# Reordering the set-up phase: edge-list loads split over two queues, gather indices transposed and staged ahead of the segment-end work

A Trainium2 kernel in raw Bass, reviewed for correctness before it was run.

## The reference

~~~python
import numpy as np
import jax
import jax.numpy as jnp
def _softmax(x, axis=-1):
    return jax.nn.softmax(x, axis=axis)
def _gelu(x):
    return jax.nn.gelu(x, approximate=True)
def _silu(x):
    return jax.nn.silu(x)
def _sigmoid(x):
    return jax.nn.sigmoid(x)
def _layernorm(x, axis=-1, eps=1e-05):
    m = jnp.mean(x, axis=axis, keepdims=True)
    v = jnp.var(x, axis=axis, keepdims=True)
    return (x - m) / jnp.sqrt(v + eps)
def _scatter_add(tgt, idx, src, axis=0):
    return tgt.at[idx].add(src)
def _segment_sum(src, seg, n):
    return jax.ops.segment_sum(src, seg, n)
kernel_name = 'mk_gnn_preln_d1_gnn_r64_00b106'
def setup_inputs(seed: int=0):
    np.random.seed(seed)
    _w = jnp.asarray
    def _rec_inputs():
        import jax
        import jax.numpy as jnp
        _gk = jax.random.key(seed)
        x = -0.0003713 + 1 * jax.random.normal(jax.random.fold_in(_gk, 1), (100000, 128), jnp.float32)
        src = jax.random.randint(jax.random.fold_in(_gk, 2), (25000,), 0, 100000, jnp.int32)
        dst = jnp.minimum((100000 * jax.random.uniform(jax.random.fold_in(_gk, 3), (25000,)) ** 2.0).astype(jnp.int32), 99999)
        _o = jnp.argsort(dst, stable=True)
        src = src[_o]
        dst = dst[_o]
        return (x, src, dst)
    x, src, dst = _rec_inputs()
    def _L0_gnn_setup():
        import jax, jax.numpy as jnp
        import numpy as np
        N = 100000
        E = 15625
        D_IN = 128
        D_OUT = 128
        key = jax.random.key(seed)
        ks = jax.random.split(key, 6)
        ego_embedding = jax.random.normal(ks[0], (N, D_IN), dtype=jnp.float32)
        norm = jax.random.uniform(ks[1], (N, 1), dtype=jnp.float32)
        src = jax.random.randint(ks[2], (E,), 0, N, dtype=jnp.int32)
        dst = jax.random.randint(ks[3], (E,), 0, N, dtype=jnp.int32)
        s = 1.0 / np.sqrt(D_IN)
        W1 = jax.random.uniform(ks[4], (D_IN, D_OUT), dtype=jnp.float32, minval=-s, maxval=s)
        W2 = jax.random.uniform(ks[5], (D_IN, D_OUT), dtype=jnp.float32, minval=-s, maxval=s)
        return {'ego_embedding': ego_embedding, 'norm': norm, 'src': src, 'dst': dst, 'W1': W1, 'W2': W2}
    _L0_gnn_all = _L0_gnn_setup()
    _L0_gnn_in = {k: v for k, v in _L0_gnn_all.items() if k in ('W1', 'W2')}
    del _L0_gnn_all
    return {'x': x, 'src': src, 'dst': dst, 'L0_gnn_W1': _L0_gnn_in['W1'], 'L0_gnn_W2': _L0_gnn_in['W2']}
def reference(x, src, dst, L0_gnn_W1, L0_gnn_W2):
    import jax
    import jax.numpy as jnp
    def _L0_gnn_ref(ego_embedding, norm, src, dst, W1, W2):
        import jax, jax.numpy as jnp
        import numpy as np
        N = 100000
        E = 15625
        D_IN = 128
        D_OUT = 128
        h_src = ego_embedding[src]
        h_dst = ego_embedding[dst]
        msg = h_src @ W1 + h_src * h_dst @ W2
        msg = msg * (norm[src] * norm[dst])
        h_N = jax.ops.segment_sum(msg, dst, num_segments=N)
        h_N = h_N + ego_embedding @ W1
        h = jnp.where(h_N >= 0, h_N, 0.2 * h_N)
        nrm = jnp.sqrt(jnp.sum(h * h, axis=1, keepdims=True))
        h = h / jnp.maximum(nrm, 1e-12)
        return h
    deg = jnp.maximum(jax.ops.segment_sum(jnp.ones(dst.shape, jnp.float32), dst, num_segments=100000), 1.0)
    deg_isqrt = deg ** (-0.5)
    h = jnp.maximum(_layernorm(x, axis=-1), 0.0)
    x = x + _L0_gnn_ref(h, deg_isqrt[:, None], src, dst, L0_gnn_W1, L0_gnn_W2)
    return x
_drawn_inputs = setup_inputs
def setup_inputs(seed=0):
    import zlib
    import numpy as np
    out = dict(_drawn_inputs(seed))
    spreads = {}
    factors = {'L0_gnn_W2': 3.703}
    for name, (base, spread) in spreads.items():
        noise = np.random.default_rng([zlib.crc32(name.encode()), seed]).standard_normal(out[name].shape)
        drawn = base * np.exp(spread * noise) if base else spread * noise
        out[name] = jnp.asarray(drawn.astype(out[name].dtype))
    for name, factor in factors.items():
        out[name] = (out[name] * factor).astype(out[name].dtype)
    return out
~~~

## The kernel before

This version passed the check below.

Parts that the change does not touch are left out, as marked.

~~~python
from contextlib import ExitStack
import numpy as np
import concourse.bass as bass
from concourse import mybir
ALU = mybir.AluOpType
ACT = mybir.ActivationFunctionType
AX = mybir.AxisListType
F32 = mybir.dt.float32
F16 = mybir.dt.float16
BF16 = mybir.dt.bfloat16
I32 = mybir.dt.int32
P = 128
D = 128
EPS = 1e-5
NORM_MIN = 1e-12
SLOPE = 0.2
TD = 16
TE = 4
TS = TD + 2 * TE
NZ = 4
NQ = TD // 4
BUFS = 4
HS = 6
XBUFS = 12
UN = 12
# ... lines 26 to 34 left out
def gnn_preln_kernel(nc, x, src, dst, W1, W2, out):
    N = x.shape[0]
    E = src.shape[0]
    CH = P * TD
    STEPS = -(-N // CH)
    G = STEPS * TE
    assert G * P >= E and D == x.shape[1]
    LASTP = (N - (STEPS - 1) * CH) // TD
    assert (STEPS - 1) * CH + LASTP * TD == N
    Q = G // 2
    QW = 2 * P
    QF = E // QW
    QR = E - QF * QW
    assert QF == Q - 1 and 0 < QR < QW
    RW = G
    RL = E - (P - 1) * RW
    assert 0 < RL <= RW and 2 * (RW + 1) <= 512
    RX = RW + 1
    BEYOND = 1 << 17
    assert N < BEYOND
    PAD = float(1 << 20)
    AHEAD = 5
    LAG = AHEAD + 3
    STAGED = AHEAD + 2
    LOOPS = (STEPS - 1 - AHEAD) // UN
    srcd = nc.dram_tensor("src_rows", [Q, QW], F32).ap()
    nfd = nc.dram_tensor("same_segment", [Q, QW], BF16).ap()
    GP = G * P
    CW = 4 * P
    padded = nc.dram_tensor("padded_edges", [2, GP], I32).ap()
    sdst = nc.dram_tensor("sorted_dst", [GP + 2, 1], I32).ap()
    ssrc = nc.dram_tensor("sorted_src", [GP + 2, 1], I32).ap()
    flagd = nc.dram_tensor("late_flag", [1, 1], I32).ap()
    lated = nc.dram_tensor("edge_rows", [Q * P, 2 * D], F32).ap()
    with ExitStack() as ctx:
        def sb(name, shape, dt=F32):
            return ctx.enter_context(nc.sbuf_tensor(name, shape, dt))
        def sem(name):
            return ctx.enter_context(nc.semaphore(name))
# ... lines 74 to 120 left out
        junk2 = cjk[:].rearrange("p t w -> p (t w)")[:, 0:HS * D].rearrange("p (r f) -> p r f", r=HS)
        idx = sb("idx", [P, STEPS + LAG, 3, 2, 2], I32)
        idl = sb("idl", [P, Q, 2], I32)
        nd = sb("nd", [P, Q, 2])
        stage = sb("stage", [P, XBUFS, 3 * TE], I32)
        lstage = sb("lstage", [P, 2, 2], I32)
        nf16 = sb("nf16", [Q, QW], BF16)
        rowi = sb("rowi", [Q, 2], I32)
        lim = sb("lim", [Q, 1])
        endc = sb("endc", [Q, 7])
        flr = sb("flr", [Q, 1])
        fli = sb("fli", [1, 1], I32)
        ucol = sb("ucol", [Q, 1])
        umax = sb("umax", [1, 1])
        ufli = sb("ufli", [1, 1], I32)
        lrow = sb("lrow", [P, 2, 2 * D])
        nat = xo[0:Q, 1, 0:5 * QW].bitcast(I32).rearrange("q (a w) -> q a w", a=5)
        natf = xo[0:Q, 0, :].rearrange("q (a w) -> q a w", a=8)
        df, nf, nl, cloc, fsm, flf, onesq, ioq = (ye[0:Q, k // 2, k % 2 * QW:(k % 2 + 1) * QW] for k in range(8))
        rows = ybuf[0:1, 0, 0:9 * P].rearrange("o (r p) -> o r p", r=9)
        iotai = oe[:, 0, :, :].rearrange("p t f -> p (t f)")[:, 0:QW].bitcast(I32)
        fdp = xo[:, 1, 5 * QW:5 * QW + 2 * RW].bitcast(I32).rearrange("p (a w) -> p a w", a=2)
        fdd = xo[:, 1, 5 * QW + 2 * RW:5 * QW + 3 * RW].bitcast(I32)
        alike, change = agg[:, 0, 0:P], agg[:, 1, 0:P]
        masks = xin[:, 0, :].rearrange("p (k w) -> p k w", k=4)
        crow, crowf, cjunk, cio = (xin[:, 1, k * CW:(k + 1) * CW] for k in range(4))
        cioi = xin[:, 2, 0:CW].bitcast(I32)
        crowi = crow.bitcast(I32)
        place = xin[:, 2, CW:CW + 1].bitcast(I32)
        placek = xin[:, 2, CW + 1:CW + 5]
        tie = xin[:, 2, CW + 5:CW + 9]
        guardi = xin[0:1, 2, CW + 9:CW + 10].bitcast(I32)
        thr, dcf, cacc, rank = (xin[:, 2, 3 * P * 2 + k * G:3 * P * 2 + (k + 1) * G] for k in range(4))
        ecol = xin[:, 3, 0:3 * G].bitcast(I32).rearrange("p (g c) -> p g c", c=3)
        estage = xin[:, 3, 3 * G:3 * G + 6].bitcast(I32).rearrange("p (b c) -> p b c", b=2)
        pt = ctx.enter_context(nc.psum_tensor("pt", [P, 2, 512], F32))
        pu = ctx.enter_context(nc.psum_tensor("pu", [P, 2, 512], F32))
        pe_s = ctx.enter_context(nc.psum_tensor("pe_s", [P, 512], F32))
        pe_d = ctx.enter_context(nc.psum_tensor("pe_d", [P, 512], F32))
        acc = ctx.enter_context(nc.psum_tensor("acc", [P, 512], F32))
        pe_x = ctx.enter_context(nc.psum_tensor("pe_x", [P, 512], F32))
        pe_m = pe_s
        sums = acc[:, 0:BUFS * (TD + TE)].rearrange("p (b t) -> p b t", b=BUFS)
        turned = [pt[:, 0, :], pt[:, 1, :], pu[:, 0, :], pu[:, 1, :], pe_s[:]]
        s_filled = sem("s_filled")
        s_nat = sem("s_nat")
        s_w = sem("s_w")
        s_zero = sem("s_zero")
        s_ident = sem("s_ident")
        s_iota = sem("s_iota")
        s_const = sem("s_const")
        s_ch = sem("s_ch")
        s_endc = sem("s_endc")
        s_carryrow = sem("s_carryrow")
        s_late = sem("s_late")
        s_ends = sem("s_ends")
        s_carry = sem("s_carry")
        s_firstc = sem("s_firstc")
        s_firsts = sem("s_firsts")
        s_totalrow = sem("s_totalrow")
        s_totals = sem("s_totals")
        s_natf = sem("s_natf")
        s_turn = sem("s_turn")
        s_idx = sem("s_idx")
        s_nfd = sem("s_nfd")
        s_fd = sem("s_fd")
        s_ftab = sem("s_ftab")
        s_first = sem("s_first")
        s_firstrow = sem("s_firstrow")
        s_alike = sem("s_alike")
        s_early = sem("s_early")
        s_flag = sem("s_flag")
        s_unsorted = sem("s_unsorted")
        s_urow = sem("s_urow")
        s_uflag = sem("s_uflag")
        u_begin = sem("u_begin")
# ... lines 197 to 263 left out
        def has(i, d):
            return i is None or 0 <= i + d < STEPS
        def whole(n):
            return [(0, n // 16 * 16), (n // 16 * 16, n)] if n % 16 else [(0, n)]
        def chunk(t, s, i, d):
            if i is not None and i + d == STEPS - 1:
                return t[(STEPS - 1) * CH:N, :].rearrange("(p t) f -> p (t f)", t=TD), whole(LASTP)
            return t[bass.ds(s(d) * CH, CH), :].rearrange("(p t) f -> p (t f)", t=TD), whole(P)
        def more(i, d):
            return 16 * (len(whole(LASTP)) - 1) if i is not None and i + d == STEPS - 1 else 0
        def more_out(i, d):
            return 16 * (2 * len(whole(LASTP)) - 1) if i is not None and i + d == STEPS - 1 else 0
        block = ctx.enter_context(nc.Block())
        @block.sync
        def _(sp):
            sp.dma_start(w1[:], W1).then_inc(s_w, 16)
            sp.dma_start(w2[:], W2).then_inc(s_w, 16)
            sp.wait_ge(s_filled, 1)
            flat = lambda t, a, b, q: t[a:b].rearrange("(q w) -> q w", q=q)
            for row, shift in ((0, 0), (2, 1), (3, None)):
                rows_of = flat(src, 0, QF * QW, QF) if shift is None else flat(dst, shift, QF * QW + shift, QF)
                for lo, hi in whole(QF):
                    sp.dma_start(nat[lo:hi, row, :], rows_of[lo:hi]).then_inc(s_nat, 16)
            sp.dma_start(nat[1:QF, 1, :], flat(dst, QW - 1, QF * QW - 1, QF - 1)).then_inc(s_nat, 16)
            sp.dma_start(nat[0:1, 1, 1:QW], flat(dst, 0, QW - 1, 1)).then_inc(s_nat, 16)
            sp.dma_start(nat[QF:Q, 0, 0:QR], flat(dst, QF * QW, E, 1)).then_inc(s_nat, 16)
            sp.dma_start(nat[QF:Q, 1, 0:QR + 1], flat(dst, QF * QW - 1, E, 1)).then_inc(s_nat, 16)
            sp.dma_start(nat[QF:Q, 2, 0:QR - 1], flat(dst, QF * QW + 1, E, 1)).then_inc(s_nat, 16)
            sp.dma_start(nat[QF:Q, 3, 0:QR], flat(src, QF * QW, E, 1)).then_inc(s_nat, 16)
            for a, at in ((0, 0), (1, 1)):
                for lo, hi in ((0, 112), (112, P - 1)):
                    sp.dma_start(fdp[at + lo:at + hi, a, :], flat(dst, lo * RW, hi * RW, hi - lo)).then_inc(s_fd, 16)
            sp.dma_start(fdp[P - 1:P, 0, 0:RL], flat(dst, (P - 1) * RW, E, 1)).then_inc(s_fd, 16)
            sp.dma_start(fdp[0:1, 1, 0:RL], flat(dst, (P - 1) * RW, E, 1)).then_inc(s_fd, 16)
            sp.wait_ge(s_endc, 1)
            sp.dma_start(nfd, nf16[:]).then_inc(s_nfd, 16)
            sp.dma_start(srcd, natf[:, 0, :]).then_inc(s_nfd, 16)
            sp.wait_ge(s_nfd, 32)
            same_flat = nfd.rearrange("q w -> (q w)")
            src_flat = srcd.rearrange("q w -> (q w)")
            def load_srow(s, d):
                sp.dma_start(
                    srow[:, s.buf(d), :],
                    src_flat[bass.ds(s(d) * (TE * P), TE * P)].rearrange("(o w) -> o w", o=1).to_broadcast([P, TE * P]),
                ).then_inc(srow_loaded[s.buf(d)], 16)
            for i in range(3):
                load_srow(Step(0, 0), i)
            sp.wait_ge(s_late, 1)
            sp.dma_start(flagd, fli[:]).then_inc(s_flag, 16)
            def do(s, i):
                if has(i, 0):
                    if has(i, -4):
                        sp.wait_ge(f_done, s(-3))
                    src_rows, parts = chunk(x, s, i, 0)
                    for half, loaded in enumerate((x_loaded, x_loaded2)):
                        f = slice(half * TD * D // 2, (half + 1) * TD * D // 2)
                        for lo, hi in parts:
                            sp.dma_start(xin[lo:hi, s.buf(), f], src_rows[lo:hi, f]).then_inc(loaded[s.buf()], 16)
                    sp.dma_start(
                        same[:, s.buf(), :],
# ... lines 324 to 329 left out
                if i == STEPS + 3:
                    dst_rows, parts = chunk(out, s, i, -4)
                    for half, done in enumerate((half_done, last_done)):
                        f = slice(half * TD * D // 2, (half + 1) * TD * D // 2)
                        sp.wait_ge(done, 1)
                        for lo, hi in parts:
                            sp.dma_start(dst_rows[lo:hi, f], xo[lo:hi, s.buf(-4, 2), f]
                                         ).then_inc(out_stored[s.buf(-4)], 16)
                    sp.wait_ge(f_done, s(-3))
                elif has(i, -4):
                    sp.wait_ge(f_done, s(-3))
                    dst_rows, parts = chunk(out, s, i, -4)
                    for lo, hi in parts:
                        sp.dma_start(dst_rows[lo:hi], xo[lo:hi, s.buf(-4, 2), :]).then_inc(out_stored[s.buf(-4)], 16)
                if has(i, -4):
                    sp.dma_start(lated[bass.ds(s(-4) * (2 * P), 2 * P), :].rearrange("(h p) w -> p h w", h=2),
# ... lines 346 to 348 left out
            for b in range(BUFS):
                n = len(range(b, STEPS, BUFS))
                sp.wait_ge(out_stored[b], 16 * n + (more_out(STEPS - 1, 0) if b == (STEPS - 1) % BUFS else 0))
                sp.wait_ge(late_stored[b], 16 * n)
        @block.gpsimd
        def _(pool):
            pool.memset(idx[:], 0).then_inc(s_blank, 1)
            pool.memset(ident[:], 0.0).then_inc(s_zero, 1)
            pool.iota(iotai, pattern=[[1, QW]], base=0, channel_multiplier=0)
            pool.iota(rowi[:, 0:1], pattern=[[0, 1]], base=0, channel_multiplier=1).then_inc(s_iota, 1)
            pool.wait_ge(s_zero, 1)
# ... lines 360 to 363 left out
            with pool.If(unsorted > 0):
                pool.wait_ge(u_begin, 1)
                for a, row in enumerate((0, 3)):
                    pool.dma_start(padded[a].rearrange("(q w) -> q w", q=Q), nat[:, row, :]).then_inc(u_pad, 16)
                pool.iota(cioi, pattern=[[1, CW]], base=0, channel_multiplier=0)
                pool.iota(place, pattern=[[0, 1]], base=0, channel_multiplier=1)
# ... lines 370 to 380 left out
                def load_chunk(c):
                    pool.dma_start(crowi, padded[0, bass.ds(c * CW, CW)].rearrange("(o w) -> o w", o=1)
                                   .to_broadcast([P, CW])).then_inc(u_row, 16)
                load_chunk(0)
                with pool.Fori(1, GP // CW) as c:
# ... lines 386 to 447 left out
            def do(s, i):
                if i is None or i >= STAGED - AHEAD:
                    pool.wait_ge(staged, s(AHEAD - STAGED + 1))
                if has(i, AHEAD):
                    gather_rows(s, i, AHEAD)
                if has(i, -3):
# ... lines 454 to 460 left out
                    pool.sem_inc(p_scatter)
                    row = s.buf(AHEAD, XBUFS)
                    for k in range(TE):
                        scatter(oe[:, b, k, :], stage[:, row, 2 * TE + k:2 * TE + k + 1], scattered[b])
            steps(pool, do, STEPS + 2)
            pool.wait_ge(s_flag, 16)
            late = pool.value_load(flagd, min_val=0, max_val=1)
            for b in range(BUFS):
                n = len(range(b, STEPS, BUFS))
                pool.wait_ge(scattered[b], 16 * TE * n)
                pool.wait_ge(out_stored[b], 16 * n + (more_out(STEPS - 1, 0) if b == (STEPS - 1) % BUFS else 0))
                pool.wait_ge(late_stored[b], 16 * n)
            with pool.If(late > 0):
# ... lines 474 to 489 left out
                    put(half * 2 + 1, 1, half)
                    put(half * 2 + 2, 0, half + 1)
                put(Q - 1, 1, Q // 2 - 1, last=True)
                pool.wait_ge(late_put, 32 * Q)
            pool.nop()
        @block.vector
        def _(dve):
            link = [0]
            def chain(ins):
                link[0] += 1
                ins.then_inc(s_ch, 1)
                dve.wait_ge(s_ch, link[0])
            dve.memset(fdp[:, 0, :], BEYOND)
            dve.memset(fdp[:, 1, :], BEYOND)
            dve.memset(nat[:, 0, :], int(PAD))
            dve.memset(nat[:, 1:3, :], -1)
            dve.memset(nat[:, 3, :], 0).then_inc(s_filled, 1)
            dve.memset(eps[:], EPS)
            dve.memset(ones[:], 1.0)
            dve.memset(rows, 0.0)
            dve.memset(onesq, 1.0)
            dve.memset(guard[:], NORM_MIN * NORM_MIN)
            dve.memset(d2[:], 1.0)
            dve.memset(spread[:], 1.0 / D)
            dve.wait_ge(s_iota, 1)
            dve.tensor_scalar(ioq, iotai[0:Q, :], 1.0, None, ALU.add)
            chain(dve.tensor_scalar(rowi[:, 1:2], rowi[:, 0:1], 1, None, ALU.logical_shift_right))
            dve.tensor_scalar(lim[:], rowi[:, 1:2], float(CH), float(CH - 1), ALU.mult, ALU.add)
            dve.wait_ge(s_ident, 1)
            dve.tensor_scalar(nident[:], ident[:], -1.0, None, ALU.mult).then_inc(s_const, 1)
            dve.wait_ge(s_nat, 16 * (6 + 3 * len(whole(QF))))
            dve.scalar_tensor_tensor(flf, nat[:, 1, :], 0.0, nat[:, 0, :], ALU.add, ALU.is_gt, accum_out=ucol[:]
                                     ).then_inc(s_unsorted, 1)
            def local(chain):
                dve.tensor_copy(natf[:, 0, :], nat[:, 3, :])
                chain(dve.tensor_copy(df, nat[:, 0, :]))
                dve.tensor_scalar(natf[:, 1, :], df, float(N - 1), None, ALU.min)
                chain(dve.tensor_tensor(nf, nat[:, 0, :], nat[:, 1, :], ALU.is_equal))
                dve.tensor_tensor(nl, nat[:, 0, :], nat[:, 2, :], ALU.is_equal)
                dve.tensor_copy(nf16[:], nf)
                chain(dve.tensor_tensor_scan(cloc, nf, onesq, 0.0, ALU.mult, ALU.add))
                dve.tensor_copy(endc[:, 0:1], cloc[:, QW - 1:QW])
                dve.tensor_copy(endc[:, 2:3], nf[:, 0:1])
                dve.scalar_tensor_tensor(endc[:, 1:2], cloc[:, QW - 1:QW], float(QW), nf[:, 0:1],
                                         ALU.is_equal, ALU.mult)
                chain(dve.tensor_tensor(fsm, cloc, ioq, ALU.is_equal))
                chain(dve.tensor_scalar(flf, df, lim[:, 0:1], None, ALU.is_gt))
                chain(dve.tensor_tensor(natf[:, 7, :], flf, nl, ALU.max))
                chain(dve.scalar_tensor_tensor(natf[:, 3, :], natf[:, 7, :], PAD, df, ALU.mult, ALU.add))
                chain(dve.tensor_scalar(natf[:, 7, :], flf, -1.0, 1.0, ALU.mult, ALU.add))
                chain(dve.tensor_tensor(flf, natf[:, 7, :], nl, ALU.max))
                chain(dve.scalar_tensor_tensor(natf[:, 4, :], flf, PAD, df, ALU.mult, ALU.add))
                chain(dve.tensor_scalar(flf, natf[:, 4, :], float(N), None, ALU.is_lt))
                chain(dve.tensor_reduce(endc[:, 4:5], flf, AX.X, ALU.max))
            dve.wait_ge(s_unsorted, 1)
            local(chain)
            dve.wait_ge(s_urow, 1)
            chain(dve.tensor_reduce(umax[:], pe_x[0:1, 0:Q], AX.X, ALU.max))
            dve.tensor_scalar(ufli[:], umax[:], 1.0, None, ALU.min).then_inc(s_uflag, 1)
            dve.wait_ge(s_uflag, 1)
            unsorted = dve.value_load(ufli[:], min_val=0, max_val=1)
            with dve.If(unsorted > 0):
                ulink = [0]
                def uchain(ins, after=0):
                    ulink[0] += 1
                    ins.then_inc(u_ch, 1)
                    dve.wait_ge(u_ch, ulink[0] + after)
                dve.nop().then_inc(u_begin, 1)
# ... lines 558 to 560 left out
                for k in range(4):
                    last = dve.tensor_scalar(placek[:, k:k + 1], place, float(k * P), None, ALU.add)
                uchain(last)
                for k in range(4):
                    dve.tensor_scalar(masks[:, k, :], cio, placek[:, k:k + 1], None, ALU.is_lt)
                dve.memset(rank, 0.0)
                uchain(dve.tensor_copy(dcf, ecol[:, :, 1]))
                uchain(dve.tensor_scalar(thr, dcf, 0.5, None, ALU.add))
                before = ulink[0]
                each = 1 + G + 4 + 2
                with dve.Fori(0, GP // CW) as c:
                    dve.wait_ge(u_row, c * 16 + 16)
                    dve.wait_ge(u_ch, c * each + before)
                    dve.tensor_copy(crowf, crowi).then_inc(u_used, 1)
                    dve.wait_ge(u_used, c + 1)
                    dve.tensor_copy(thr[:, bass.ds(c * 4, 4)], dcf[:, bass.ds(c * 4, 4)]).then_inc(u_ch, 1)
                    with dve.Fori(0, G) as g:
                        dve.wait_ge(u_ch, c * each + g + (before + 1))
                        dve.tensor_scalar(cjunk, crowf, thr[:, bass.ds(g, 1)], None, ALU.is_lt, ALU.add,
                                          accum_out=cacc[:, bass.ds(g, 1)]).then_inc(u_ch, 1)
                    for k in range(4):
                        dve.wait_ge(u_ch, c * each + (before + 1 + G + k))
                        dve.scalar_tensor_tensor(cjunk, crowf, dcf[:, bass.ds(c * 4 + k, 1)], masks[:, k, :],
                                                 ALU.is_equal, ALU.mult, accum_out=tie[:, k:k + 1]).then_inc(u_ch, 1)
                    dve.wait_ge(u_ch, c * each + (before + 1 + G + 4))
                    dve.tensor_tensor(rank, rank, cacc, ALU.add).then_inc(u_ch, 1)
                    dve.wait_ge(u_ch, c * each + (before + 2 + G + 4))
                    dve.tensor_tensor(rank[:, bass.ds(c * 4, 4)], rank[:, bass.ds(c * 4, 4)], tie, ALU.add
                                      ).then_inc(u_ch, 1)
                dve.wait_ge(u_ch, GP // CW * each + before)
                dve.tensor_scalar(ecol[:, :, 0], rank, 1.0, None, ALU.add).then_inc(u_rank, 1)
                dve.wait_ge(u_rank, 1)
                dve.wait_ge(u_back, 112)
                local(lambda ins: uchain(ins, GP // CW * each))
            dve.tensor_copy(endc[:, 3:4], endc[:, 0:1]).then_inc(s_endc, 1)
            dve.wait_ge(s_turn, 1)
            dve.wait_ge(s_blank, 1)
            for a in range(3):
                for h in range(2):
                    row = LAG if a == 2 else 0
                    last = dve.tensor_copy(idx[:, row:row + STEPS, a, :, h],
                                           turned[a][:, h * P:h * P + Q].rearrange("p (b q) -> p b q", q=2))
            last.then_inc(s_idx, 1)
            dve.wait_ge(s_idx, 1)
            dve.tensor_copy(stage[:, 0:STAGED, :],
                            idx[:, 0:STAGED, :, :, :].rearrange("p o a q h -> p o (a q h)")).then_inc(s_staged, 1)
            dve.wait_ge(s_ends, 1)
            for k in range(3):
                dve.tensor_copy(rows[0:1, k, 0:Q], pe_s[0:1, k * P:k * P + Q])
            chain(dve.tensor_reduce(rows[0:1, 5, 0:1], pe_s[0:1, 3 * P:3 * P + Q], AX.X, ALU.max))
            dve.tensor_copy(fli[:], rows[0:1, 5, 0:1]).then_inc(s_late, 1)
            chain(dve.tensor_tensor_scan(rows[0:1, 3, 0:Q], rows[0:1, 1, 0:Q], rows[0:1, 0, 0:Q], 0.0,
                                         ALU.mult, ALU.add))
            dve.tensor_tensor(rows[0:1, 4, 1:Q], rows[0:1, 2, 1:Q], rows[0:1, 3, 0:Q - 1], ALU.mult).then_inc(s_carryrow, 1)
            dve.wait_ge(s_carry, 1)
            chain(dve.tensor_copy(flr[:], pe_d[0:Q, 0:1]))
            chain(dve.scalar_tensor_tensor(natf[:, 7, :], fsm, flr[:, 0:1], cloc, ALU.mult, ALU.add))
            chain(dve.tensor_scalar(fsm, nl, -1.0, 1.0, ALU.mult, ALU.add))
            chain(dve.tensor_tensor(flf, fsm, natf[:, 7, :], ALU.mult))
            chain(dve.tensor_tensor_scan(cloc[:, ::-1], nl[:, ::-1], flf[:, ::-1], 0.0, ALU.mult, ALU.add))
            dve.tensor_copy(endc[:, 5:6], cloc[:, 0:1])
            dve.tensor_scalar(endc[:, 6:7], cloc[:, 0:1], 0.0, None, ALU.is_equal).then_inc(s_firstc, 1)
            chain(dve.tensor_scalar(fsm, cloc, 0.0, None, ALU.is_equal))
            dve.wait_ge(s_firsts, 1)
            for k in range(2):
                last = dve.tensor_copy(rows[0:1, 6 + k, 0:Q], pe_s[0:1, k * P:k * P + Q])
            chain(last)
            dve.tensor_tensor_scan(rows[0:1, 8, Q - 1::-1], rows[0:1, 7, Q - 1::-1], rows[0:1, 6, Q - 1::-1], 0.0,
                                   ALU.mult, ALU.add).then_inc(s_totalrow, 1)
            dve.wait_ge(s_totals, 1)
            chain(dve.tensor_copy(flr[:], pe_d[0:Q, 0:1]))
            dve.scalar_tensor_tensor(natf[:, 7, :], fsm, flr[:, 0:1], cloc, ALU.mult, ALU.add
                                     ).then_inc(s_natf, 1)
            for h in range(2):
                dve.tensor_copy(idl[:, :, h], turned[3][:, h * P:h * P + Q])
                dve.tensor_scalar(s4[:, :, h], turned[0][:, h * P:h * P + Q], 0.25, None, ALU.mult)
            dve.wait_ge(s_turn, 2)
            for h in range(2):
                last = dve.tensor_scalar(nd[:, :, h], turned[4][:, h * P:h * P + Q], 1.0 / D, None, ALU.mult)
            last.then_inc(s_idx, 1)
            dve.wait_ge(s_fd, 16 * 6)
            chain(dve.tensor_scalar(fdp[:], fdp[:], BEYOND, None, ALU.min))
            chain(dve.tensor_copy(first[:], fdp[:, 0, 0:1]))
            chain(dve.memset(first[0:1, :], -1.0))
            dve.tensor_scalar(edge[:], first[:], -1.0, 0.5, ALU.mult, ALU.add).then_inc(s_first, 1)
            chain(dve.tensor_scalar(cjk[:, 0, :], fdp[:, 1, :], first[:, 0:1], None, ALU.is_equal, ALU.add, accum_out=fcarf[:]))
            dve.wait_ge(s_firstrow, 1)
            chain(dve.tensor_scalar(alike, pe_x[:, 0:P], first[:, 0:1], None, ALU.is_equal))
            dve.tensor_tensor(change[:, 1:P], alike[:, 1:P], alike[:, 0:P - 1], ALU.subtract)
            dve.tensor_tensor(change[:, 0:1], alike[:, 0:1], alike[:, P - 1:P], ALU.add).then_inc(s_alike, 1)
            chain(dve.tensor_scalar(fdp[0:1, 1, :], fdp[0:1, 1, :], -1, None, ALU.mult))
            chain(dve.tensor_tensor(fdd, fdp[:, 0, :], fdp[:, 1, :], ALU.subtract))
            dve.tensor_scalar(fdp[:, 0, :], fdd, 7, None, ALU.logical_shift_right)
            chain(dve.tensor_scalar(fdp[:, 1, :], fdd, 127, None, ALU.bitwise_and))
            dve.tensor_scalar(ftab[:, 0, 0:RW], fdp[:, 0, :], 16.0, None, ALU.mult)
            dve.tensor_scalar(ftab[:, 1, 0:RW], fdp[:, 1, :], 0.125, None, ALU.mult)
            dve.wait_ge(s_early, 1)
            dve.tensor_copy(ecars[:, 0:1], pe_x[:, P:P + 1])
# ... lines 659 to 733 left out
            def out_edges(s, first, last, done=None):
# ... lines 735 to 739 left out
                if done is not None:
                    row.then_inc(done, 1)
            def out_dense(s, first, last, done=None):
                b = s.buf(-2)
# ... lines 744 to 747 left out
                if done is not None:
                    row.then_inc(done, 1)
            def leaky_quarter(s, q):
                yq = ybuf[:, s.buf(-1), q * 512:(q + 1) * 512]
# ... lines 752 to 770 left out
            def do(s, i):
# ... lines 772 to 859 left out
                elif i == STEPS - 1:
                    out_edges(s, 0, TE)
                    out_dense(s, 0, TD, f_done)
                else:
                    if has(i, -2):
                        out_edges(s, 0, 2)
# ... lines 866 to 911 left out
                    dve.wait_ge(msg_done, s())
                    dve.scalar_tensor_tensor(ye[:, s.buf(-1), :], mb, SLOPE, mb, ALU.mult, ALU.max
                                             ).then_inc(ye_done, 1)
            steps(dve, do, STEPS + 1)
        @block.scalar
        def _(act):
            def row_signs(s, d, i=None):
                h = s.buf(d, 2)
                act.wait_ge(srow_loaded[s.buf(d)], s.dma(d))
                if i is None or i + d >= 2:
                    act.wait_ge(lk_done, s(d - 1) * 2)
                act.activation(ge[:, h, :], srow[:, s.buf(d), :], ACT.Sign, bias=edge[:, 0:1]).then_inc(ge_done, 1)
            act.wait_ge(s_first, 1)
            for d in range(3):
                row_signs(Step(0, 0), d, 0)
            act.wait_ge(d2_ready, 1)
            act.activation(dd[:], d2[:], ACT.Sqrt).then_inc(dd_ready, 1)
            def do(s, i):
                def relu_quarter(q):
                    act.wait_ge(t_done, s() * NQ + (q + 1))
                    if q >= 2 or has(i, -1):
                        act.wait_ge(m_done, s() * NQ + (q - 1))
                    act.activation(ct[:, q % 2, :], pt[:, q % 2, :], ACT.Relu).then_inc(t_evac, 1)
                def copy_quarter(q):
                    act.wait_ge(m_done, s() * NQ + (q + 1))
                    act.copy(ybuf[:, s.buf(), q * 512:(q + 1) * 512], pu[:, q % 2, :]).then_inc(u_evac, 1)
                def relu_rows(to, rows, scale, bias):
                    for t in range(TE):
                        last = act.activation(to[:, t, :], rows[:, t, :], ACT.Relu, bias=bias[:, t:t + 1],
                                              scale=scale[:, t:t + 1])
                    return last
                def squares(d, first, last):
                    b = s.buf(d)
# ... lines 945 to 961 left out
                if has(i, -2):
# ... lines 963 to 967 left out
                    last.then_inc(sq_done, 1)
                if i is None or i <= STEPS:
                    act.copy(stage[:, s.buf(STAGED, XBUFS), :],
                             idx[:, bass.ds(s(STAGED), 1), :, :, :].rearrange("p o a q h -> p (o a q h)")
                             ).then_inc(staged, 1)
                if has(i, 0):
                    relu_quarter(2)
                if has(i, -2):
                    act.wait_ge(sq_done, s(-1))
                    of = HS if i is not None and i >= STEPS else 0
                    act.copy(ss[:, b, of:TD + TE], sums[:, b, of:TD + TE]).then_inc(ss_done, 1)
                if has(i, 0):
# ... lines 980 to 991 left out
                if has(i, -1):
# ... lines 993 to 995 left out
                    act.copy(msg[:, s.buf(-1, 2), :], pe_m[:]).then_inc(msg_done, 1)
                if i is not None and i in (STEPS - 1, STEPS):
                    pass
                elif has(i, -2):
                    act.wait_ge(rd_ready, s(2))
                    for t in range(TD // 2 if i == STEPS + 1 else TD - NZ, TD):
                        row = ybuf[:, s.buf(-2), t * D:(t + 1) * D]
                        last = act.activation(row, row, ACT.Copy, scale=rd[:, s.buf(0, 2), t:t + 1])
                    last.then_inc(z_done, 1)
                late = i is not None and i >= STEPS - 1
                if has(i, -1):
                    act.wait_ge(y_done, s())
# ... lines 1008 to 1011 left out
                if has(i, -1) and not late:
                    squares(-1, 3, 5)
                if has(i, 0):
                    copy_quarter(3)
                if has(i, -1):
                    squares(-1, HS if late else 5, TD if i == STEPS else 10)
            steps(act, do, STEPS + 1)
        @block.tensor
        def _(pe):
            pe.wait_ge(s_const, 1)
            pe.wait_ge(s_unsorted, 1)
            pe.matmul(pe_x[0:1, 0:Q], ucol[:, 0:1], ident[0:Q, 0:Q], start=True, stop=True).then_inc(s_urow, 1)
            pe.wait_ge(s_endc, 1)
            for a, row in enumerate((0, 1, 3, 4)):
                for h in range(2):
                    last = pe.transpose(turned[a][:, h * P:h * P + Q], natf[:, row, h * P:(h + 1) * P], ident[0:Q, 0:Q])
            last.then_inc(s_turn, 1)
            for k, c in enumerate((0, 1, 2, 4)):
                last = pe.matmul(pe_s[0:1, k * P:k * P + Q], endc[:, c:c + 1], ident[0:Q, 0:Q], start=True, stop=True)
            last.then_inc(s_ends, 1)
            pe.wait_ge(s_carryrow, 1)
            pe.matmul(pe_d[0:Q, 0:1], rows[0:1, 4, 0:Q], ones[0:1, 0:1], start=True, stop=True).then_inc(s_carry, 1)
            pe.wait_ge(s_firstc, 1)
            for k in range(2):
                last = pe.matmul(pe_s[0:1, k * P:k * P + Q], endc[:, 5 + k:6 + k], ident[0:Q, 0:Q], start=True, stop=True)
            last.then_inc(s_firsts, 1)
            pe.wait_ge(s_totalrow, 1)
            pe.matmul(pe_d[0:Q, 0:1], rows[0:1, 8, 1:Q + 1], ones[0:1, 0:1], start=True, stop=True).then_inc(s_totals, 1)
            pe.wait_ge(s_natf, 1)
            for h in range(2):
                last = pe.transpose(turned[4][:, h * P:h * P + Q], natf[:, 7, h * P:(h + 1) * P], ident[0:Q, 0:Q])
            last.then_inc(s_turn, 1)
            pe.wait_ge(s_idx, 2)
            pe.wait_ge(s_first, 1)
            pe.matmul(pe_x[:, 0:P], first[:, 0:1].to_broadcast([P, P]), ident[:], start=True, stop=True).then_inc(s_firstrow, 1)
            pe.wait_ge(s_alike, 1)
            pe.matmul(pe_x[:, P:P + 1], change, fcarf[:, 0:1], start=True, stop=True).then_inc(s_early, 1)
            pe.wait_ge(s_ftab, 1)
            pe.wait_ge(s_w, 32)
            def lookup(s, d, half, i=None):
                h = s.buf(d, 2)
                if half == 0:
                    pe.wait_ge(ge_done, s(d + 1))
                if half or i is None or i + d > 0:
                    pe.wait_ge(early_done, s(d) * 2 + half)
                for k in range(2):
# ... lines 1058 to 1065 left out
            def do(s, i):
# ... lines 1067 to 1077 left out
                def mul_quarter(q):
# ... lines 1079 to 1081 left out
                    for t in range(4):
                        f = slice(t * D, (t + 1) * D)
                        last = pe.matmul(pu[:, q % 2, f], ct[:, q % 2, f], w1[:], start=True, stop=True)
                    last.then_inc(m_done, 1)
                if has(i, 0):
# ... lines 1087 to 1096 left out
                if has(i, -1):
                    h = s.buf(-1, 2)
                    pe.wait_ge(prod_done, s())
                    for t in range(TE):
                        f = slice(t * D, (t + 1) * D)
                        pe.matmul(pe_m[:, f], esum[:, h, f], w1[:], start=True, stop=False)
                        last = pe.matmul(pe_m[:, f], prod[:, h, f], w2[:], start=False, stop=True)
                    last.then_inc(em_done, 1)
                if has(i, 2):
# ... lines 1106 to 1120 left out
def kernel(**inputs):
# ... lines 1122 to 1125 left out
    for name in ("x", "src", "dst", "L0_gnn_W1", "L0_gnn_W2"):
        a = np.ascontiguousarray(inputs[name])
        arrays[f"in_{name}"] = a
        args.append(nc.dram_tensor(f"in_{name}", a.shape, mybir.dt.from_np(a.dtype), kind="ExternalInput").ap())
    out = nc.dram_tensor("out", arrays["in_x"].shape, F32, kind="ExternalOutput").ap()
# ... lines 1131 to 1134 left out
~~~

## The change

The change aims to shorten the serial prologue so that row gathers start sooner. Edge-list loads are split between the SP and ACT queues, and each list is loaded as soon as its own fill is done. The monolithic `local` becomes `gather_lists`, `segments` and `ends`. The src/dst gather indices are transposed and staged first, and the segment flags go to DRAM before the longer segment-end computation runs. The weight loads move behind the more urgent list loads.

~~~diff
--- before.py
+++ after.py
@@ -180,8 +180,10 @@
         s_totalrow = sem("s_totalrow")
         s_totals = sem("s_totals")
         s_natf = sem("s_natf")
         s_turn = sem("s_turn")
+        s_gidx = sem("s_gidx")
+        s_lists = sem("s_lists")
         s_idx = sem("s_idx")
         s_nfd = sem("s_nfd")
         s_fd = sem("s_fd")
         s_ftab = sem("s_ftab")
@@ -275,28 +277,26 @@
             return 16 * (2 * len(whole(LASTP)) - 1) if i is not None and i + d == STEPS - 1 else 0
         block = ctx.enter_context(nc.Block())
         @block.sync
         def _(sp):
-            sp.dma_start(w1[:], W1).then_inc(s_w, 16)
-            sp.dma_start(w2[:], W2).then_inc(s_w, 16)
             sp.wait_ge(s_filled, 1)
             flat = lambda t, a, b, q: t[a:b].rearrange("(q w) -> q w", q=q)
-            for row, shift in ((0, 0), (2, 1), (3, None)):
-                rows_of = flat(src, 0, QF * QW, QF) if shift is None else flat(dst, shift, QF * QW + shift, QF)
-                for lo, hi in whole(QF):
-                    sp.dma_start(nat[lo:hi, row, :], rows_of[lo:hi]).then_inc(s_nat, 16)
+            for lo, hi in whole(QF):
+                sp.dma_start(nat[lo:hi, 0, :], flat(dst, 0, QF * QW, QF)[lo:hi]).then_inc(s_nat, 16)
+            sp.dma_start(nat[QF:Q, 0, 0:QR], flat(dst, QF * QW, E, 1)).then_inc(s_nat, 16)
+            sp.wait_ge(s_filled, 3)
             sp.dma_start(nat[1:QF, 1, :], flat(dst, QW - 1, QF * QW - 1, QF - 1)).then_inc(s_nat, 16)
             sp.dma_start(nat[0:1, 1, 1:QW], flat(dst, 0, QW - 1, 1)).then_inc(s_nat, 16)
-            sp.dma_start(nat[QF:Q, 0, 0:QR], flat(dst, QF * QW, E, 1)).then_inc(s_nat, 16)
             sp.dma_start(nat[QF:Q, 1, 0:QR + 1], flat(dst, QF * QW - 1, E, 1)).then_inc(s_nat, 16)
-            sp.dma_start(nat[QF:Q, 2, 0:QR - 1], flat(dst, QF * QW + 1, E, 1)).then_inc(s_nat, 16)
-            sp.dma_start(nat[QF:Q, 3, 0:QR], flat(src, QF * QW, E, 1)).then_inc(s_nat, 16)
+            sp.wait_ge(s_filled, 4)
             for a, at in ((0, 0), (1, 1)):
                 for lo, hi in ((0, 112), (112, P - 1)):
                     sp.dma_start(fdp[at + lo:at + hi, a, :], flat(dst, lo * RW, hi * RW, hi - lo)).then_inc(s_fd, 16)
             sp.dma_start(fdp[P - 1:P, 0, 0:RL], flat(dst, (P - 1) * RW, E, 1)).then_inc(s_fd, 16)
             sp.dma_start(fdp[0:1, 1, 0:RL], flat(dst, (P - 1) * RW, E, 1)).then_inc(s_fd, 16)
-            sp.wait_ge(s_endc, 1)
+            sp.dma_start(w1[:], W1).then_inc(s_w, 16)
+            sp.dma_start(w2[:], W2).then_inc(s_w, 16)
+            sp.wait_ge(s_lists, 1)
             sp.dma_start(nfd, nf16[:]).then_inc(s_nfd, 16)
             sp.dma_start(srcd, natf[:, 0, :]).then_inc(s_nfd, 16)
             sp.wait_ge(s_nfd, 32)
             same_flat = nfd.rearrange("q w -> (q w)")
@@ -498,13 +498,13 @@
             def chain(ins):
                 link[0] += 1
                 ins.then_inc(s_ch, 1)
                 dve.wait_ge(s_ch, link[0])
+            dve.memset(nat[:, 0, :], int(PAD)).then_inc(s_filled, 1)
+            dve.memset(nat[:, 3, :], 0).then_inc(s_filled, 1)
+            dve.memset(nat[:, 1:3, :], -1).then_inc(s_filled, 1)
             dve.memset(fdp[:, 0, :], BEYOND)
-            dve.memset(fdp[:, 1, :], BEYOND)
-            dve.memset(nat[:, 0, :], int(PAD))
-            dve.memset(nat[:, 1:3, :], -1)
-            dve.memset(nat[:, 3, :], 0).then_inc(s_filled, 1)
+            dve.memset(fdp[:, 1, :], BEYOND).then_inc(s_filled, 1)
             dve.memset(eps[:], EPS)
             dve.memset(ones[:], 1.0)
             dve.memset(rows, 0.0)
             dve.memset(onesq, 1.0)
@@ -519,15 +519,17 @@
             dve.tensor_scalar(nident[:], ident[:], -1.0, None, ALU.mult).then_inc(s_const, 1)
             dve.wait_ge(s_nat, 16 * (6 + 3 * len(whole(QF))))
             dve.scalar_tensor_tensor(flf, nat[:, 1, :], 0.0, nat[:, 0, :], ALU.add, ALU.is_gt, accum_out=ucol[:]
                                      ).then_inc(s_unsorted, 1)
-            def local(chain):
+            def gather_lists(chain):
                 dve.tensor_copy(natf[:, 0, :], nat[:, 3, :])
                 chain(dve.tensor_copy(df, nat[:, 0, :]))
-                dve.tensor_scalar(natf[:, 1, :], df, float(N - 1), None, ALU.min)
+                chain(dve.tensor_scalar(natf[:, 1, :], df, float(N - 1), None, ALU.min))
+            def segments():
                 chain(dve.tensor_tensor(nf, nat[:, 0, :], nat[:, 1, :], ALU.is_equal))
                 dve.tensor_tensor(nl, nat[:, 0, :], nat[:, 2, :], ALU.is_equal)
-                dve.tensor_copy(nf16[:], nf)
+                dve.tensor_copy(nf16[:], nf).then_inc(s_lists, 1)
+            def ends():
                 chain(dve.tensor_tensor_scan(cloc, nf, onesq, 0.0, ALU.mult, ALU.add))
                 dve.tensor_copy(endc[:, 0:1], cloc[:, QW - 1:QW])
                 dve.tensor_copy(endc[:, 2:3], nf[:, 0:1])
                 dve.scalar_tensor_tensor(endc[:, 1:2], cloc[:, QW - 1:QW], float(QW), nf[:, 0:1],
@@ -540,10 +542,9 @@
                 chain(dve.tensor_tensor(flf, natf[:, 7, :], nl, ALU.max))
                 chain(dve.scalar_tensor_tensor(natf[:, 4, :], flf, PAD, df, ALU.mult, ALU.add))
                 chain(dve.tensor_scalar(flf, natf[:, 4, :], float(N), None, ALU.is_lt))
                 chain(dve.tensor_reduce(endc[:, 4:5], flf, AX.X, ALU.max))
-            dve.wait_ge(s_unsorted, 1)
-            local(chain)
+            gather_lists(chain)
             dve.wait_ge(s_urow, 1)
             chain(dve.tensor_reduce(umax[:], pe_x[0:1, 0:Q], AX.X, ALU.max))
             dve.tensor_scalar(ufli[:], umax[:], 1.0, None, ALU.min).then_inc(s_uflag, 1)
             dve.wait_ge(s_uflag, 1)
@@ -590,21 +591,27 @@
                 dve.wait_ge(u_ch, GP // CW * each + before)
                 dve.tensor_scalar(ecol[:, :, 0], rank, 1.0, None, ALU.add).then_inc(u_rank, 1)
                 dve.wait_ge(u_rank, 1)
                 dve.wait_ge(u_back, 112)
-                local(lambda ins: uchain(ins, GP // CW * each))
-            dve.tensor_copy(endc[:, 3:4], endc[:, 0:1]).then_inc(s_endc, 1)
+                gather_lists(lambda ins: uchain(ins, GP // CW * each))
+            dve.tensor_copy(endc[:, 3:4], ucol[:]).then_inc(s_gidx, 1)
+            def turned_index(a, row):
+                for h in range(2):
+                    last = dve.tensor_copy(idx[:, row:row + STEPS, a, :, h],
+                                           turned[a][:, h * P:h * P + Q].rearrange("p (b q) -> p b q", q=2))
+                return last
+            segments()
             dve.wait_ge(s_turn, 1)
             dve.wait_ge(s_blank, 1)
-            for a in range(3):
-                for h in range(2):
-                    row = LAG if a == 2 else 0
-                    last = dve.tensor_copy(idx[:, row:row + STEPS, a, :, h],
-                                           turned[a][:, h * P:h * P + Q].rearrange("p (b q) -> p b q", q=2))
-            last.then_inc(s_idx, 1)
+            turned_index(0, 0)
+            turned_index(1, 0).then_inc(s_idx, 1)
             dve.wait_ge(s_idx, 1)
             dve.tensor_copy(stage[:, 0:STAGED, :],
                             idx[:, 0:STAGED, :, :, :].rearrange("p o a q h -> p o (a q h)")).then_inc(s_staged, 1)
+            ends()
+            dve.tensor_copy(endc[:, 3:4], endc[:, 0:1]).then_inc(s_endc, 1)
+            dve.wait_ge(s_turn, 2)
+            turned_index(2, LAG).then_inc(s_idx, 1)
             dve.wait_ge(s_ends, 1)
             for k in range(3):
                 dve.tensor_copy(rows[0:1, k, 0:Q], pe_s[0:1, k * P:k * P + Q])
             chain(dve.tensor_reduce(rows[0:1, 5, 0:1], pe_s[0:1, 3 * P:3 * P + Q], AX.X, ALU.max))
@@ -633,9 +640,9 @@
                                      ).then_inc(s_natf, 1)
             for h in range(2):
                 dve.tensor_copy(idl[:, :, h], turned[3][:, h * P:h * P + Q])
                 dve.tensor_scalar(s4[:, :, h], turned[0][:, h * P:h * P + Q], 0.25, None, ALU.mult)
-            dve.wait_ge(s_turn, 2)
+            dve.wait_ge(s_turn, 3)
             for h in range(2):
                 last = dve.tensor_scalar(nd[:, :, h], turned[4][:, h * P:h * P + Q], 1.0 / D, None, ALU.mult)
             last.then_inc(s_idx, 1)
             dve.wait_ge(s_fd, 16 * 6)
@@ -920,8 +927,18 @@
                 act.wait_ge(srow_loaded[s.buf(d)], s.dma(d))
                 if i is None or i + d >= 2:
                     act.wait_ge(lk_done, s(d - 1) * 2)
                 act.activation(ge[:, h, :], srow[:, s.buf(d), :], ACT.Sign, bias=edge[:, 0:1]).then_inc(ge_done, 1)
+            def list_rows(t, a, b, q):
+                return t[a:b].rearrange("(q w) -> q w", q=q)
+            act.wait_ge(s_filled, 2)
+            for lo, hi in whole(QF):
+                act.dma_start(nat[lo:hi, 3, :], list_rows(src, 0, QF * QW, QF)[lo:hi]).then_inc(s_nat, 16)
+            act.dma_start(nat[QF:Q, 3, 0:QR], list_rows(src, QF * QW, E, 1)).then_inc(s_nat, 16)
+            act.wait_ge(s_filled, 3)
+            for lo, hi in whole(QF):
+                act.dma_start(nat[lo:hi, 2, :], list_rows(dst, 1, QF * QW + 1, QF)[lo:hi]).then_inc(s_nat, 16)
+            act.dma_start(nat[QF:Q, 2, 0:QR - 1], list_rows(dst, QF * QW + 1, E, 1)).then_inc(s_nat, 16)
             act.wait_ge(s_first, 1)
             for d in range(3):
                 row_signs(Step(0, 0), d, 0)
             act.wait_ge(d2_ready, 1)
@@ -1020,13 +1037,18 @@
         def _(pe):
             pe.wait_ge(s_const, 1)
             pe.wait_ge(s_unsorted, 1)
             pe.matmul(pe_x[0:1, 0:Q], ucol[:, 0:1], ident[0:Q, 0:Q], start=True, stop=True).then_inc(s_urow, 1)
-            pe.wait_ge(s_endc, 1)
-            for a, row in enumerate((0, 1, 3, 4)):
+            def turn_lists(a, row):
                 for h in range(2):
                     last = pe.transpose(turned[a][:, h * P:h * P + Q], natf[:, row, h * P:(h + 1) * P], ident[0:Q, 0:Q])
-            last.then_inc(s_turn, 1)
+                return last
+            pe.wait_ge(s_gidx, 1)
+            turn_lists(0, 0)
+            turn_lists(1, 1).then_inc(s_turn, 1)
+            pe.wait_ge(s_endc, 1)
+            turn_lists(2, 3)
+            turn_lists(3, 4).then_inc(s_turn, 1)
             for k, c in enumerate((0, 1, 2, 4)):
                 last = pe.matmul(pe_s[0:1, k * P:k * P + Q], endc[:, c:c + 1], ident[0:Q, 0:Q], start=True, stop=True)
             last.then_inc(s_ends, 1)
             pe.wait_ge(s_carryrow, 1)
@@ -1040,9 +1062,9 @@
             pe.wait_ge(s_natf, 1)
             for h in range(2):
                 last = pe.transpose(turned[4][:, h * P:h * P + Q], natf[:, 7, h * P:(h + 1) * P], ident[0:Q, 0:Q])
             last.then_inc(s_turn, 1)
-            pe.wait_ge(s_idx, 2)
+            pe.wait_ge(s_idx, 3)
             pe.wait_ge(s_first, 1)
             pe.matmul(pe_x[:, 0:P], first[:, 0:1].to_broadcast([P, P]), ident[:], start=True, stop=True).then_inc(s_firstrow, 1)
             pe.wait_ge(s_alike, 1)
             pe.matmul(pe_x[:, P:P + 1], change, fcarf[:, 0:1], start=True, stop=True).then_inc(s_early, 1)
~~~

## The check

The check is the build for the chip, then a run in the instruction-level simulator with its race detector on. The run must end, and the outputs must be finite and agree with the reference within bounds. The ways it can end:

A. it passes
B. a data race: two accesses to the same memory (SBUF, PSUM or DRAM) that nothing orders, a PSUM bank conflict among them
C. a semaphore race: a wait that different increments can meet, or an increment or clear that is not ordered with a wait and can change what the wait sees
D. deadlock or hang: instructions wait on each other for ever, whether the build finds the cycle, the simulator stops, or the run times out
E. NaN or inf turns up in an output or on the way
F. wrong values: finite, but they differ from the reference by more than the check allows
G. a read of memory that was never written or still holds another tile's data, or an access out of bounds
H. the build refuses the kernel: no space, an operand or instruction that the hardware rules do not allow, or a check of the builder such as low-precision accumulation
I. the chip stops the program with an error

## The review, before the run

Constants: STEPS = 49, Q = 98, QF = 97, QR = 168, `whole(QF)` has two parts, LAG = 8, STAGED = 7.

**Fills against loads.** VectorE now increments `s_filled` four times, in order: row 0, row 3, rows 1:3, then `fdp`.
- SP writes row 0 after 1, row 1 after 3 and `fdp` after 4. ACT writes row 3 after 2 and row 2 after 3. Each DMA therefore follows its own memset.
- The `fdp[:, 0, :]` memset has no increment, but the next one on the same in-order engine carries it. The earlier version relied on the same thing.
- Loads that overlap later memsets touch disjoint columns of `xo`.

**`s_nat` count.** SP issues 2+1 for row 0 and 3 for row 1. ACT issues 3 for row 3 and 3 for row 2. That is 12 DMAs, or 192, and the wait is `16 * (6 + 3 * 2)` = 192. Two queues share the semaphore, but the only visible wait is for the full sum, so no subset can meet it. ACT's slices match the removed SP ones: `QR - 1` elements from `QF * QW + 1`.

**Dropped `dve.wait_ge(s_unsorted, 1)`.** The first operations of `gather_lists` touch `natf` rows 0 and 1, `df` and `nat`, not `flf` or `ucol`. `flf` is first rewritten in `ends`, many chained waits later. The new read of `ucol` follows the `s_urow` wait, and PE raises `s_urow` only after `s_unsorted`.

**`s_gidx`.** Both `natf` rows are complete before the copy that raises it. That copy writes `endc[:, 3:4]`, a column PE never reads (it uses 0, 1, 2, 4, 5, 6). PE transposes rows 0 and 1 while VectorE runs `segments`, which writes only `nf`, `nl` and `nf16`.

**`s_lists`.** It is attached to the `nf16` copy, whose source `nf` was chained. `natf[:, 0, :]` is older still, so both SP stores are ordered. `ends` writes `natf` rows 3, 4 and 7, so it does not touch row 0 while `srcd` is being stored. `srow` loads start earlier; no visible alias of `srow` exists.

**`s_turn` and `s_idx`.** PE increments `s_turn` after lists 0/1, 2/3 and 4; VectorE waits for 1, 2 and 3 in matching places. `s_idx` rises at index 1, index 2 and `nd`; PE waits for 3 before it reuses PSUM.

**Early staging.** `stage` copies `idx[:, 0:7]`. List 2 goes to `idx[:, 8:57, 2]`, so the staged rows of list 2 hold only the Pool zero fill, ordered by `s_blank`, as before. ACT's later copies of `idx` follow `s_first`, which comes after list 2 on VectorE.

**PSUM banks.** `pt`, `pu`, `pe_s`, `pe_d`, `acc` and `pe_x` fill the eight banks.
- While VectorE reads `pt`, PE waits on `s_endc`.
- While VectorE reads `turned[2]` in `pu`, PE writes `pe_s`.
- `turned[0]`, read late for `s4`, survives because PE waits for `s_idx` 3 before the main loop.

**Chains and deadlock.** `segments` and `ends` sit outside the `If` and use the outer `chain`, so the static link counts hold on both paths. The inputs sort dst, so the unsorted branch is not taken. The s_gidx, s_turn 1, s_endc, s_turn 2, s_ends sequence has no cycle. ACT's new waits need only memsets.

**Weights.** They load later, and PE still waits for `s_w` 32. Arithmetic and operand values are unchanged.

**Least trusted place.** `s_staged` now fires before `ends`, so Pool gathers overlap the use of `df`, `nf`, `onesq` and `ioq` in `ye`, and of `natf` rows 3 and 4. The gather destinations are in omitted lines. The earlier version already overlapped gathers with scratch in the same `ye` and `xo` tensors, so an alias is unlikely. An omitted wait on the renumbered `s_idx` or `s_turn` is the other residual risk.

Chances: A 87%, B 5%, C 3%, D 2%, E 0.5%, F 1%, G 0.5%, H 0.5%, I 0.5%.

Forecast: A

## The result

The version passed the check. It also gave the right result on a Trainium2 chip.

## Which parts matter

Each of these was run through the same check:

- the change without its part at lines 298 to 506 (from `sp.wait_ge(s_endc, 1)`) of the kernel before: deadlocked ("DeadlockException: Deadlock detected! / simulate(): machine quiescent with 44 timeline(s) still parked — deadlock: /   core 0 I-1879: parked on SemWait { wait: SyncWait { sync_type: semaphore, id: 101, ant_name: Some("s_nat"), wait_mode: sem_ge_imm, wait_value: Some(192), wait_reg: None }, receive_overhead_ns: 7 }")
- the change without its part at lines 637 to 924 (from `dve.wait_ge(s_turn, 2)`) of the kernel before: deadlocked ("DeadlockException: Deadlock detected! / simulate(): machine quiescent with 44 timeline(s) still parked — deadlock: /   core 0 I-1881: parked on SemWait { wait: SyncWait { sync_type: semaphore, id: 101, ant_name: Some("s_nat"), wait_mode: sem_ge_imm, wait_value: Some(192), wait_reg: None }, receive_overhead_ns: 7 }")

## Why

The change holds because the fills, the split loads and the PE/VectorE handshakes were changed together, while the `s_nat` total and the staged rows stay as they were. With N = 100000 and E = 25000, STEPS is 49, Q is 98, QF is 97 and `whole(QF)` has two pieces.

**Fills and loads.** VectorE raises `s_filled` four times, in the order row 0, row 3, rows 1 and 2, `fdp`. SP waits for 1, 3 and 4, and ACT waits for 2 and 3. Each load therefore starts after the memset of its own region. All twelve list loads feed one wait: SP issues 3 for row 0 and 3 for row 1, and ACT issues 3 for row 3 and 3 for row 2. That gives 12 × 16 = 192, exactly `dve.wait_ge(s_nat, 16 * (6 + 3 * len(whole(QF))))`. The two queues may finish in any order, because the one `s_nat` wait shown asks for the full sum.

Both runs with a part left out confirm this coupling.
- **Without lines 298 to 506**, the old memset block returns, whose single increment is on `nat[:, 3, :]`. In VectorE's code order that increment comes first and the `s_nat` wait later, with no further `s_filled` increment after it. SP stops at `sp.wait_ge(s_filled, 3)` and ACT at `act.wait_ge(s_filled, 2)`. Only row 0's three loads have run, which is 48 of 192. The tool shows the `s_nat` wait parked at `wait_value: Some(192)`.
- **Without lines 637 to 924**, ACT's six loads are missing. VectorE's four fills precede its wait, so SP can finish its six list loads, but these give 96. No instruction in that program supplies the rest.

**Transposes.** PE raises `s_turn` after lists 0 and 1, after lists 2 and 3, and after list 4. While VectorE copies lists 0 and 1 out of `pt`, PE waits at `pe.wait_ge(s_endc, 1)`, which VectorE raises only later. While VectorE copies list 2 out of `pu`, PE writes `pe_s`, another bank.

The `nd` read now waits for `dve.wait_ge(s_turn, 3)`. A stale 2 there would already be met, and VectorE could read `pe_s` during the last transposes. That slip was not run alone: the second run restored the 2 but stopped at `s_nat` first. A stale `pe.wait_ge(s_idx, 2)` is milder, because the `s_first` wait on the next line is raised after the `nd` reads (not run).

**Early staging.** The copy of `idx[:, 0:STAGED, ...]` now runs before list 2 is written. STAGED is 7, and list 2 begins at row LAG = 8. The staged rows of list 2 hold Pool's zero fill, ordered by `dve.wait_ge(s_blank, 1)`. An offset below 7 would have staged zeros in place of real indices (not run).

**Early stores.** `s_lists` sits on the copy into `nf16`. That copy comes after the chained `nf`, and `natf[:, 0, :]` is older still. `ends` writes `natf` rows 3, 4 and 7, so the `srcd` store reads a stable row.

**Chains.** Only `gather_lists` is repeated inside the `If`, with `uchain`. `segments` and `ends` run once, outside it, so the `s_ch` numbers agree on both paths.

**Not settled.** `dst` is sorted in the inputs, so the unsorted branch is not exercised by them. Pool's gather destinations are in lines left out, so their independence from the scratch in `ye` and `xo` rests on the pass. No timing is shown.

## On a chip

The version also gave the right result on a Trainium2 chip, which agrees with the simulator pass for sorted input. A right result does not by itself rule out a fault that depends on timing. The Trainium skill's page "DMA: Bandwidth & Descriptors" says that only the full semaphore count means all data has landed, and the `s_nat` wait in the code asks for the full 192 over both queues. The unsorted branch on the chip, and whether gathers really start sooner, are covered by nothing shown.

## The review in hindsight

The forecast was right. The deciding step was counting both sides of the split loads: "That is 12 DMAs, or 192", together with matching each `s_filled` wait to its own memset. The two runs with a part left out failed on exactly that sum, one through missing fill increments and one through missing ACT loads.

One sentence is too broad: "PE waits for 3 before it reuses PSUM." PE rewrites `pe_s` twice before that wait, for the first-edge sums and for list 4. Those reuses are ordered by `s_firstc` and `s_natf`, which VectorE raises after its own reads of `pe_s`. The review also did not notice that the `s_first` wait directly after `s_idx` 3 covers the `nd` and `s4` reads, so that wait is less critical than the review implies.

The place it trusted least was argued from the earlier version's behaviour. The lines that would decide it are left out, and the pass is what closes it.

## What to carry to other kernels

When set-up loads are split over two queues, recount every increment of the shared completion semaphore and wait only for the full sum. In this change both runs with a part left out deadlocked, and the tool shows that one wait parked in each. When one fill signal becomes several, change the increments and all waits on every queue together: here the old block with its single increment left both loading queues short. A part left out that stops at an early wait says nothing about later waits in the same part, so check those by reading.
